# A change to a kernel

A Trainium2 kernel in raw Bass. Each change is traced through the code before it is run; then its result is given, and at the end why.

## The inputs

The reference program's inputs, by name, type and shape:

~~~text
x: float32 [64, 64, 256]
ctx_2048: float32 [64, 64, 256]
mask_BxS2_ff1: float32 [64, 64]
g_xattn: float32 [2]
g_ffn: float32 [2]
L0_xattn_Wq: float32 [64, 64]
L0_xattn_bq: float32 [64]
L0_xattn_Wk: float32 [64, 64]
L0_xattn_bk: float32 [64]
L0_xattn_Wv: float32 [64, 64]
L0_xattn_bv: float32 [64]
L0_xattn_Wo: float32 [64, 64]
L0_xattn_bo: float32 [64]
L0_ffn_router_w: float32 [256, 8]
L0_ffn_gate_proj: float32 [8, 256, 128]
L0_ffn_up_proj: float32 [8, 256, 128]
L0_ffn_down_proj: float32 [8, 128, 256]
L1_xattn_Wq: float32 [256, 256]
L1_xattn_bq: float32 [256]
L1_xattn_Wk: float32 [256, 256]
L1_xattn_bk: float32 [256]
L1_xattn_Wv: float32 [256, 256]
L1_xattn_bv: float32 [256]
L1_xattn_Wqf: float32 [64, 16]
L1_xattn_Wkf: float32 [64, 16]
L1_xattn_Wo: float32 [256, 256]
L1_xattn_bo: float32 [256]
L1_ffn_ln_w: float32 [256]
L1_ffn_ff_ln_w: float32 [256]
L1_ffn_wq: float32 [256, 2048]
L1_ffn_wk: float32 [256, 512]
L1_ffn_wv: float32 [256, 512]
L1_ffn_wo: float32 [2048, 256]
L1_ffn_wg: float32 [256, 16]
L1_ffn_w1: float32 [16, 256, 256]
L1_ffn_w3: float32 [16, 256, 256]
L1_ffn_w2: float32 [16, 256, 256]
~~~

## The kernel

This version passes the check below. Parts that the changes do not touch are left out, as marked.

~~~python
from contextlib import ExitStack
import numpy as np
import concourse.bass as bass
from concourse import mybir
fp32 = mybir.dt.float32
fp32r = mybir.dt.float32r
ALU = mybir.AluOpType
ACT = mybir.ActivationFunctionType
AX = mybir.AxisListType.X
BATCH, SEQ, DIM = 64, 64, 256
ROWS = BATCH * SEQ
PART = 128
TILES = ROWS // PART
# ... lines 14 to 20 left out
        self.live = not isinstance(k, int) or 0 <= self.n < TILES
    def plus(self, d):
        return Tile(self.k, self.c + d)
def past(eng, sem, count):
    if not (isinstance(count, int) and count <= 0):
        eng.wait_ge(sem, count)
# ... lines 27 to 32 left out
def stage_softmax_attention(nc, x_in, x_out, ctx, c):
    HEADS, GROUPS, KC, T, HALF, PAIRS = 16, 4, 8, 256, 2, 8
# ... lines 35 to 37 left out
    sb = lambda n, s, d=fp32: st.enter_context(nc.sbuf_tensor("soft_" + n, s, d))
    sem = lambda n: nc.alloc_semaphore("soft_" + n)
    with st:
# ... lines 41 to 44 left out
        ident_f, ident = sb("ident_f", [PART, PART]), sb("ident", [PART, PART], fp32r)
# ... lines 46 to 56 left out
        top = sb("top", [PART, 2, HALF, PART], fp32r)
        peak = sb("peak", [PART, 2, T], fp32r)
        vaug = sb("vaug", [PART, 4, HALF, HEADS, 32])
        prob = sb("prob", [PART, 4, 2, 2 * T])
# ... lines 61 to 69 left out
        const_in, zeroed, gate_ready, shift_ready = sem("const_in"), sem("zeroed"), sem("gate"), sem("shift")
        ident_ready, rep_init, bias_mm = sem("ident"), sem("rep_init"), sem("bias_mm")
# ... lines 72 to 78 left out
        b_ready, prob_ready, pv_done, o_out = sem("b"), sem("prob"), sem("pv"), sem("o_out")
# ... lines 80 to 86 left out
        live = lambda n: 0 <= n < TILES
# ... lines 88 to 90 left out
        with nc.Block() as block:
            @block.sync
            def _(sp):
                for dst, src in ((w_in, c["sa_w_in"]), (w_out, c["sa_w_out"]), (cos_t, c["sa_cos"]),
                                 (sin_t, c["sa_sin"]), (cols, c["sa_cols"]), (ident_f, c["ident"])):
                    sp.dma_start(dst[:], src).then_inc(const_in, 16)
# ... lines 97 to 105 left out
                sp.wait_ge(zeroed, 6)
# ... lines 107 to 137 left out
            def _(pool):
                pool.memset(half_neg[:], -0.5).then_inc(zeroed, 1)
                pool.memset(roped[:], 0.0).then_inc(zeroed, 1)
                pool.memset(blank[:], 0.0).then_inc(zeroed, 1)
                pool.memset(top[:].bitcast(fp32), 0.0).then_inc(zeroed, 1)
                pool.memset(vaug[:], 0.0).then_inc(zeroed, 1)
                pool.wait_ge(zeroed, 5)
                pool.memset(vaug[:, :, :, :, KC:2 * KC], 1.0).then_inc(zeroed, 1)
                pool.wait_ge(zeroed, 6)
                pool.wait_ge(rep_init, 1)
                for i in every:
# ... lines 149 to 168 left out
                    if live(n):
# ... lines 170 to 173 left out
                        pool.tensor_tensor(roped[:], by_cos[:], by_sin[:], ALU.add).then_inc(roped_ready, 1)
                        pool.wait_ge(hi_ready, n + 1)
                        pool.tensor_tensor(parts[:, n % 2, 0:4:2, :], roped[:].rearrange("p (n t) -> p n t", n=2),
                                           parts[:, n % 2, 1:4:2, :].bitcast(fp32), ALU.subtract).then_inc(lo_ready, 1)
# ... lines 178 to 182 left out
            def _(act):
                act.wait_ge(const_in, 16 * NCONST)
                act.wait_ge(zeroed, 6)
# ... lines 186 to 189 left out
                def exp(i, k):
                    if live(i):
                        act.wait_ge(b_ready, PAIRS * i + k + 1)
                        past(act, pv_done, GROUPS * i + k // 2 - 1)
                        act.activation(prob[:, k % 4, :, :], p_b[:].rearrange("p (h s) -> p h s", h=2), ACT.Exp
                                       ).then_inc(prob_ready, 1)
# ... lines 196 to 240 left out
            def _(dve):
                dve.wait_ge(const_in, 16 * NCONST)
                dve.wait_ge(zeroed, 6)
                dve.tensor_copy(ident[:], ident_f[:]).then_inc(ident_ready, 1)
# ... lines 245 to 248 left out
                def rope(n, rotated):
# ... lines 250 to 254 left out
                    for s in range(2):
                        b = 2 * s + int(rotated)
                        dve.scalar_tensor_tensor(out=out[:, s * T:(s + 1) * T], in0=p_x[1][:, s * T:(s + 1) * T],
                                                 scalar=cols[:, b:b + 1], in1=table[:, s * T:(s + 1) * T],
                                                 op0=ALU.add, op1=ALU.mult).then_inc(done, 1)
# ... lines 260 to 271 left out
                for i in every:
# ... lines 273 to 288 left out
                    if live(new):
                        dve.wait_ge(rstd_ready, new + 1)
                        past(dve, qkrot_ready, new - 1)
                        dve.tensor_scalar(xn[:, new % 2, :], xt[:, new % RING, :], mv[:, 0:1], rstd[:],
                                          ALU.subtract, ALU.mult).then_inc(xn_ready, 1)
# ... lines 294 to 302 left out
            def _(pe):
                pe.wait_ge(const_in, 16 * NCONST)
# ... lines 305 to 336 left out
                def values(i, g):
                    if not live(i):
                        return
                    pe.wait_ge(prob_ready, PAIRS * i + 2 * g + 2)
# ... lines 341 to 441 left out
CHUNK = 512
# ... lines 443 to 449 left out
def stage_experts(nc, name, x_in, x_out, w_gate, w_up, w_down, c, EXPERTS, HIDDEN, TOP, norm, skip=None):
    KC = DIM // PART
# ... lines 452 to 467 left out
    sem = lambda n: nc.alloc_semaphore(f"{name}_{n}")
    xs_rows = c["moe_rows"]
    ys_rows = [nc.dram_tensor(f"{name}_ys_rows{h}", (SLOTS, DIM), fp32, kind="Internal").ap() for h in range(HALVES)]
    with st:
        def sb(n, s, d=fp32, of=st):
            return of.enter_context(nc.sbuf_tensor(f"{name}_{n}", s, d))
# ... lines 474 to 489 left out
        ident, router = sb("ident", [PART, PART]), sb("router", [PART, KC, EXPERTS])
# ... lines 491 to 508 left out
        p_s, p_rank, p_count, p_map = p_y, p_gu[0], p_gu[1], p_at[0]
        const_in, zeroed, gate_ready = sem("const_in"), sem("zeroed"), sem("gate")
# ... lines 511 to 514 left out
        t_ready, ht_ready, s_ready, score_out = sem("t"), sem("ht"), sem("s"), sem("score_out")
# ... lines 516 to 532 left out
        with nc.Block() as block:
            @block.sync
            def _(sp):
# ... lines 536 to 548 left out
                for dst, src in consts:
                    sp.dma_start(dst[:], src).then_inc(const_in, 16)
# ... lines 551 to 588 left out
            def _(pool):
                pool.memset(score[:], LOWEST).then_inc(zeroed, 1)
                pool.memset(taken[:], LOWEST).then_inc(zeroed, 1)
                for r in run:
                    pool.memset(r[:], 0.0).then_inc(zeroed, 1)
                pool.memset(half_neg[:], -0.5).then_inc(zeroed, 1)
                pool.wait_ge(zeroed, 5)
# ... lines 596 to 625 left out
            def _(act):
                act.wait_ge(const_in, 16 * NCONST)
                act.activation(gate[:], g_col[:], ACT.Tanh).then_inc(gate_ready, 1)
                act.wait_ge(zeroed, 5)
                def keep(j):
                    act.wait_ge(s_ready, j + 1)
# ... lines 632 to 635 left out
                def scores(h):
# ... lines 637 to 673 left out
            def _(dve):
                stats_done, routed, sums = Ticks(), Ticks(), Ticks()
                dve.wait_ge(zeroed, 5)
                dve.wait_ge(const_in, 16 * NCONST)
# ... lines 678 to 697 left out
                def scale(g):
                    dve.wait_ge(rstd_ready, g + 1)
                    for t in range(GRP * g, GRP * (g + 1)):
# ... lines 701 to 703 left out
                        else:
                            dve.tensor_scalar(hn[:, t, :], hn[:, t, :], mv[:, t, 0:1], rstd[:, t:t + 1],
                                              ALU.subtract, ALU.mult).then_inc(hn_ready, 1)
                def choose(h):
# ... lines 708 to 721 left out
                    dve.tensor_reduce(count[:], picked[:].rearrange("p t e -> p e t"), AX, ALU.add).then_inc(count_ready, 1)
                def share(h):
# ... lines 724 to 726 left out
                    dve.tensor_reduce(wsum[:], weight[:], AX, ALU.add).then_inc(route, routed.one())
# ... lines 728 to 737 left out
                def place(h):
# ... lines 739 to 743 left out
                    dve.tensor_reduce(blocks_of[:], above, AX, ALU.add).then_inc(route, routed.one())
# ... lines 745 to 747 left out
                    while d < EXPERTS:
                        dve.wait_ge(route, routed.n)
                        dve.tensor_tensor(run[1 - now][:, PAD:], run[now][:, PAD:],
                                          run[now][:, PAD - d:PAD + EXPERTS - d], ALU.add).then_inc(route, routed.one())
                        now, d = 1 - now, 2 * d
                    dve.wait_ge(route, routed.n)
                    dve.tensor_tensor(base[:], run[now][:, PAD:], blocks_of[:], ALU.subtract).then_inc(route, routed.one())
# ... lines 755 to 758 left out
                    dve.tensor_reduce(passed[:], ended[:], AX, ALU.add).then_inc(passed_ready, 1)
# ... lines 760 to 771 left out
                def match(h):
                    same = left[:, :, 0:EXPERTS]
                    for k in range(TOP):
# ... lines 775 to 779 left out
                        dve.tensor_reduce(wk[:, HT * h:HT * (h + 1), k], same, AX, ALU.add).then_inc(route, routed.one())
# ... lines 781 to 790 left out
                place(0)
# ... lines 792 to 795 left out
                for e in range(EXPERTS):
                    dve.wait_ge(whi_ready, e + 1)
                    dve.tensor_tensor(w_lo[:, e, :, :], raw[:, e % RAWS, :, :], w_hi[:, e, :, :].bitcast(fp32), ALU.subtract
                                      ).then_inc(wlo_ready, 1)
                choose(1)
                place(1)
                share(1)
                match(1)
                def combine(t):
                    dve.wait_ge(xd_in[t % 3], (32 if norm == "rms" else 16) * (t // 3 + 1))
                    dve.wait_ge(yg_in[t % 2], 16 * TOP * (t // 2 + 1))
                    row = xd[:, t % 3, :]
                    for k in range(TOP):
                        past(dve, added, sums.n if k else 0)
                        op = dve.scalar_tensor_tensor(out=row, in0=yg[:, t % 2, k, :], scalar=wk[:, t, k:k + 1], in1=row,
                                                      op0=ALU.mult, op1=ALU.add)
                        if norm == "layer" and k == TOP - 1:
# ... lines 813 to 815 left out
                    if norm == "rms":
                        dve.wait_ge(gate_ready, 1)
                        dve.wait_ge(added, sums.n)
                        dve.scalar_tensor_tensor(out=row, in0=row, scalar=gate[:], in1=sk[:, t % 3, :],
                                                 op0=ALU.mult, op1=ALU.add).then_inc(final, 1)
                for b in range(-2, ALL + 1):
                    if b + 2 < ALL:
                        dve.wait_ge(xhi_ready, b + 3)
                        past(dve, gu_mm, b + 1)
                        dve.tensor_tensor(xt_lo[:, b % 2, :, :], p_t[b % 2][:, 0:DIM].rearrange("p (k t) -> p k t", k=KC),
                                          xt_hi[:, b % 2, :, :].bitcast(fp32), ALU.subtract).then_inc(xlo_ready, 1)
# ... lines 827 to 837 left out
                    if t is not None:
# ... lines 839 to 842 left out
            def _(pe):
                pe.wait_ge(const_in, 16 * NCONST)
                def route_scores(j):
                    pe.wait_ge(ht_ready, j + 1)
                    past(pe, score_out, j - 1)
                    for t in range(2):
                        for k in range(KC):
                            mm = pe.matmul(p_s[j % 2][:, t * EXPERTS:(t + 1) * EXPERTS],
                                           ht[:, t * DIM + k * PART:t * DIM + (k + 1) * PART], router[:, k, :],
                                           start=(k == 0), stop=(k == KC - 1))
                    mm.then_inc(s_ready, 1)
                def scores(h):
                    for j in range(PAIRS * h, PAIRS * (h + 1)):
                        pe.wait_ge(hn_ready, 2 * j + 2)
                        past(pe, ht_ready, j - 1)
                        for t in range(2):
                            for k in range(KC):
                                mm = pe.transpose(p_t[j % 2][:, t * DIM + k * PART:t * DIM + (k + 1) * PART],
                                                  hn[:, 2 * j + t, k * PART:(k + 1) * PART], ident[:])
# ... lines 862 to 865 left out
                def ranks(h):
# ... lines 867 to 870 left out
                    for t in range(HT - 1):
                        rest = HT - 1 - t
                        mm = pe.matmul(ranks_[:, t + 1:, :], ones[:],
                                       picked[:, t:t + 1, :].to_broadcast([PART, rest, EXPERTS]),
# ... lines 875 to 877 left out
                    pe.matmul(p_map[0:1, 0:BLOCKS], passed[:], ident[:, 0:BLOCKS], start=True, stop=True
                              ).then_inc(map_ready, 1)
                scores(0)
                ranks(0)
                scores(1)
# ... lines 883 to 886 left out
                def turn_rows(b):
                    pe.wait_ge(xs_in[b % 3], 16 * (b // 3 + 1))
                    past(pe, xlo_ready, b - 1)
                    for k in range(KC):
                        mm = pe.transpose(p_t[b % 2][:, k * PART:(k + 1) * PART], xs[:, b % 3, k * PART:(k + 1) * PART],
                                          ident[:])
# ... lines 893 to 903 left out
                def turn_act(b):
                    pe.wait_ge(act_ready, b + 1)
                    past(pe, at_ready, b - 1)
                    for m in range(MC):
                        mm = pe.transpose(p_at[b % 2][:, m * PART:(m + 1) * PART],
                                          act_f[:, b % 2, m * PART:(m + 1) * PART], ident[:])
# ... lines 910 to 931 left out
def _layout_experts(a):
# ... lines 933 to 935 left out
    return {"ident": np.eye(128, dtype=f),
# ... lines 937 to 942 left out
def stage_linear_attention(nc, x_in, x_out, ctx, c):
    KC, TPC, HEADS, HC, F = 2, CHUNK // PART, 16, 16, 64
    PAIRS, HALF = HEADS // 2, 4
# ... lines 946 to 948 left out
    sb = lambda n, s, d=fp32: st.enter_context(nc.sbuf_tensor(f"la_{n}", s, d))
    sem = lambda n: nc.alloc_semaphore(f"la_{n}")
    with st:
# ... lines 952 to 954 left out
        ident, cols, mask = sb("ident", [PART, PART]), sb("cols", [PART, 8]), sb("mask", [PART, TILES])
# ... lines 956 to 961 left out
        t_hi, t_lo = (sb(n, [PART, 2, 2, KC, CHUNK], fp32r) for n in ("t_hi", "t_lo"))
        qk_hi, qk_lo = (sb(n, [PART, 2, 4, CHUNK], fp32r) for n in ("qk_hi", "qk_lo"))
        qf = sb("qf", [PART, 2, PAIRS, CHUNK])
# ... lines 965 to 970 left out
        bank = lambda n: st.enter_context(nc.psum_tensor(f"la_{n}", [PART, CHUNK], fp32))
        p_t, p_k, p_v, p_kv, p_q, p_y = (bank(n) for n in ("ptt", "pk", "pv", "pkv", "pq", "py"))
        p_p = [bank(f"pp{i}") for i in range(2)]
        const_in, zeroed, gate_ready = sem("const_in"), sem("zeroed"), sem("gate")
# ... lines 975 to 986 left out
        def live(ch):
            return not isinstance(ch.k, int) or 0 <= ch.n < CHUNKS
# ... lines 989 to 1007 left out
        with nc.Block() as block:
            @block.sync
            def _(sp):
                for dst, name in ((raw, "la_w"), (w_out, "la_w_out"), (ident, "ident"), (cols, "la_cols"),
                                  (mask, "la_mask"), (bv, "la_bv"), (bo, "la_bo")):
                    sp.dma_start(dst[:], c[name]).then_inc(const_in, 16)
# ... lines 1014 to 1034 left out
            def _(pool):
                pool.memset(half_neg[:], -0.5).then_inc(zeroed, 1)
                pool.memset(vb[:], 0.0).then_inc(zeroed, 1)
                pool.memset(kv[:], 0.0).then_inc(zeroed, 1)
                pool.wait_ge(zeroed, 3)
                for b in range(2):
                    pool.memset(vb[64 * b:64 * b + 64, :, :, b, :, HC:E], 1.0).then_inc(zeroed, 1)
# ... lines 1042 to 1048 left out
            def _(act):
                act.wait_ge(const_in, 16 * 7)
# ... lines 1051 to 1083 left out
            def _(dve):
                dve.wait_ge(const_in, 16 * 7)
                dve.wait_ge(whi_ready, 1)
                dve.tensor_tensor(w_lo[:], raw[:], w_hi[:].bitcast(fp32), ALU.subtract).then_inc(wlo_ready, 1)
                dve.wait_ge(gate_ready, 1)
                dve.wait_ge(zeroed, 5)
# ... lines 1090 to 1098 left out
                def normalise(ch):
                    dve.wait_ge(rstd_ready, ch.n + 1)
                    past(dve, t_ready, TPC * ch.n)
                    for t in range(TPC):
                        dve.tensor_scalar(hn[:, t, :], rows[:, ch.slot, 0, t, :], mv[:, t, 0:1], rstd[:, t:t + 1],
                                          ALU.subtract, ALU.mult).then_inc(hn_ready, 1)
                def chunk_step(ch):
                    new = ch.plus(1)
                    for t in range(TPC):
                        now, r1, r2, r4 = Row(ch, t), Row(ch, t - 1), Row(ch, t - 2), Row(ch, t - 4)
                        for half in range(2):
                            if now.live:
                                dve.wait_ge(kf_mm, 2 * now.n + half + 1)
                                past(dve, kv_mm, 2 * (now.n - 1))
                                dve.tensor_scalar(kf[:, now.slot, half * CHUNK:(half + 1) * CHUNK], p_k[:], 0.0,
                                                  mask[:, bass.ds(now.n, 1)], ALU.max, ALU.mult).then_inc(kf_ready, 1)
# ... lines 1115 to 1121 left out
                            if now.live and half == 0:
                                dve.wait_ge(v_mm, now.n + 1)
                                for b in range(2):
                                    p = slice(64 * b, 64 * b + 64)
                                    dve.tensor_tensor(vb[p, now.slot, :, b, :, 0:HC],
                                                      p_v[p, 0:DIM].rearrange("p (a h e) -> p a h e", a=PAIRS, h=2),
                                                      bv[p].rearrange("p (a h e) -> p a h e", a=PAIRS, h=2), ALU.add
# ... lines 1129 to 1131 left out
                            for m in due(t, half, *TRANSPOSE) if live(new) else ():
                                dve.wait_ge(thi_ready, TPC * new.n + m + 1)
                                at = slice(m * PART, (m + 1) * PART)
                                dve.tensor_tensor(t_lo[:, new.slot, :, :, at],
                                                  p_t[:].rearrange("p (x k t) -> p x k t", x=2, k=KC),
                                                  t_hi[:, new.slot, :, :, at].bitcast(fp32), ALU.subtract
                                                  ).then_inc(tlo_ready, 1)
                            for m in due(t, half, *QK) if live(new) else ():
                                dve.wait_ge(qkhi_ready, 4 * new.n + m + 1)
                                dve.scalar_tensor_tensor(out=qk_lo[:, new.slot, m, :], in0=p_p[m % 2][:],
                                                         scalar=cols[:, m:m + 1],
                                                         in1=qk_hi[:, new.slot, m, :].bitcast(fp32),
                                                         op0=ALU.add, op1=ALU.subtract).then_inc(qklo_ready, 1)
                            if r4.live and half == 1:
# ... lines 1146 to 1148 left out
                                dve.tensor_tensor(y[:], p_y[:, DIM:2 * DIM], bo[:], ALU.add).then_inc(y_ready, 1)
                                dve.wait_ge(y_ready, r4.n + 1)
                                dve.wait_ge(xr_s[r4.slot], 16 * (r4.turn + 1))
                                dve.scalar_tensor_tensor(out=xo[:, r4.slot, :], in0=y[:], scalar=gate[:],
                                                         in1=xr[:, r4.slot, :], op0=ALU.mult, op1=ALU.add).then_inc(xo_ready, 1)
                            if r2.live:
# ... lines 1155 to 1165 left out
                                for p, src in batches:
                                    dve.tensor_tensor(on[p, r2.slot, half * PART:(half + 1) * PART].rearrange("p (a h e) -> p a h e", a=HALF, h=2),
                                                      src[:, :, :, 0:HC],
                                                      rden[p, :, :].unsqueeze(3).to_broadcast([64, HALF, 2, HC]),
# ... lines 1170 to 1172 left out
            def _(pe):
                pe.wait_ge(const_in, 16 * 7)
                pe.wait_ge(wlo_ready, 1)
                pe.wait_ge(zeroed, 5)
# ... lines 1177 to 1188 left out
                def chunk_step(ch):
                    new = ch.plus(1)
                    for t in range(TPC):
                        now, r1, r2, r3, r4 = (Row(ch, t - d) for d in range(5))
                        for half in range(2):
                            if now.live:
# ... lines 1195 to 1198 left out
                                products(p_k[:], [(qk_hi[:, ch.slot, 2 + half, tok], qk_lo[:, ch.slot, 2 + half, tok],
                                                   w_hi[:, WFK:WFK + CHUNK], w_lo[:, WFK:WFK + CHUNK])]
# ... lines 1201 to 1221 left out
                            for m in due(t, half, *TRANSPOSE) if live(new) else ():
# ... lines 1223 to 1226 left out
                                for k in range(KC):
                                    at = slice(k * PART, (k + 1) * PART)
                                    pe.transpose(p_t[:, k * PART:(k + 1) * PART], hn[:, m, at], ident[:])
                                    mm = pe.transpose(p_t[:, DIM + k * PART:DIM + (k + 1) * PART],
                                                      rows[:, new.slot, 1, m, at], ident[:])
# ... lines 1232 to 1267 left out
                        if r3.live:
# ... lines 1269 to 1271 left out
                            for k in range(KC):
                                mm = pe.transpose(p_y[:, k * PART:(k + 1) * PART],
                                                  on[:, r3.slot, k * PART:(k + 1) * PART], ident[:])
                            mm.then_inc(ot_mm, 1)
                program(pe, chunk_step)
def _layout_linear_attention(a):
# ... lines 1278 to 1291 left out
    mask = np.ascontiguousarray(np.asarray(a["mask_BxS2_ff1"]).reshape(TILES, PART).T)
    return {"la_w": np.ascontiguousarray(np.concatenate([block(wq.T), block(wk.T), block(wv.T)] + feats, 1)),
            "la_w_out": np.ascontiguousarray(wo.T.reshape(2, PART, DIM).transpose(1, 0, 2)),
            "la_cols": cols, "la_mask": mask, "la_bv": np.tile(bv, (PART, 1)), "la_bo": np.tile(bo, (PART, 1)),
            "ident": np.eye(PART, dtype=f)}
QHEADS, KVHEADS, HD, RQ = 32, 8, 64, 4
def stage_causal_attention(nc, x_in, z_out, c):
    KC, PAIRS, TPC, M5 = 2, 4, CHUNK // PART, RQ + 1
    PIECE = 1024
    WQ, WK, WV, WO, WEND = 0, 4096, 5120, 6144, 10240
    PIECES = WEND // PIECE
    UNITS = CHUNKS * PAIRS
    STEPS = 2 * UNITS
    SPC = 2 * PAIRS
    st = ExitStack()
    sb = lambda n, s, d=fp32: st.enter_context(nc.sbuf_tensor(f"ca_{n}", s, d))
# ... lines 1308 to 1315 stand in the diff
        stats, mv = sb("stats", [PART, TPC, 6]), sb("mv", [PART, TPC, 2])
        var_eps, rstd = sb("var_eps", [PART, TPC]), sb("rstd", [PART, TPC])
        hn = sb("hn", [PART, TPC, DIM])
        ht_hi, ht_lo = (sb(n, [PART, 2, KC, CHUNK], fp32r) for n in ("ht_hi", "ht_lo"))
        q_f, q_swap = sb("q_f", [PART, 2, CHUNK]), sb("q_swap", [PART, 2, CHUNK])
        qk = sb("qk", [PART, 2, M5, CHUNK])
        qk_flat = qk[:].rearrange("p s m t -> p (s m t)")
        RAWS = 2 * M5 * CHUNK // PIECE
        raw = [qk_flat[:, n * PIECE:(n + 1) * PIECE] for n in range(RAWS)]
        v, vs = (sb(n, [PART, 2, TPC, KVHEADS * HD]) for n in ("v", "vs"))
        sm = sb("sm", [PART, 2, 2 * CHUNK])
        top, sums, rsum = (sb(n, [PART, 16]) for n in ("top", "sums", "rsum"))
        pt = sb("pt", [PART, 2, CHUNK])
        ot_hi, ot_lo = (sb(n, [PART, 2, RQ, 2 * PART], fp32r) for n in ("ot_hi", "ot_lo"))
# ... lines 1330 to 1336 stand in the diff
        stat, square, var_ready, rstd_ready = sem("stat"), sem("square"), sem("var"), sem("rstd")
        z_ready, hn_ready = sem("z"), sem("hn")
        t_ready, hthi_ready, htlo_ready = sem("t"), sem("hthi"), sem("htlo")
        pp_ready, qf_ready, cos_done, sin_done = sem("pp"), sem("qf"), sem("cos"), sem("sin")
# ... lines 1341 to 1347 stand in the diff
        y_ready, zn_ready = sem("y"), sem("zn")
        stored = [sem(f"stored{i}") for i in range(2)]
        NCONST = 7
        def step_of(n):
            return n // SPC, n % SPC
        live = lambda n: 0 <= n < STEPS
# ... lines 1354 to 1359 left out
        def fresh(n, place):
            ch, j = step_of(n)
            return ch + 1 if j == place and 0 <= ch + 1 < CHUNKS else None
        with nc.Block() as block:
            @block.sync
            def _(sp):
                for dst, name in ((ident, "ident"), (mask, "ca_mask"), (cos_q, "ca_cos_q"),
                                  (sin_q, "ca_sin_q"), (cos_k, "ca_cos_k"), (sin_k, "ca_sin_k"),
                                  (norm_w, "ca_norm_w")):
                    sp.dma_start(dst[:], c[name]).then_inc(const_in, 16)
# ... lines 1370 to 1381 left out
                for n in steps:
# ... lines 1383 to 1390 left out
                    new = fresh(n, 7)
                    if new is not None:
                        sp.wait_ge(v_ready, TPC * (new + 1))
                        past(sp, pv_ready, SPC * (new - 1))
                        for h in range(2):
                            sp.dma_start(vs[HD * h:HD * h + HD, new % 2, :, :], v[HD * (1 - h):HD * (1 - h) + HD, new % 2, :, :]
# ... lines 1397 to 1402 left out
                    new = fresh(n, 2)
                    if new is not None and new >= 1:
# ... lines 1405 to 1408 left out
            def _(pool):
                pool.memset(half_neg[:], -0.5).then_inc(zeroed, 1)
                pool.wait_ge(zeroed, 1)
                def root(ch, norm):
                    pool.wait_ge(var_ready, 2 * ch + norm)
                    pool.tensor_tensor(rstd[:], var_eps[:], half_neg[:], ALU.pow).then_inc(rstd_ready, 1)
                def add(u, m):
                    p = M5 * u + m
                    pool.wait_ge(cos_done, p + 1)
                    pool.wait_ge(sin_done, p + 1)
# ... lines 1419 to 1431 stand in the diff
                        pool.wait_ge(rsum_ready, n + 1)
# ... lines 1433 to 1438 stand in the diff
            def _(act):
                for n in range(PIECES):
                    act.wait_ge(raw_in[n % RAWS], 16 * (n // RAWS + 1))
                    act.activation(w_hi[:, n * PIECE:(n + 1) * PIECE], raw[n % RAWS], ACT.Copy).then_inc(whi_ready, 1)
                def fetch(u, m):
# ... lines 1444 to 1453 left out
                for n in steps:
# ... lines 1455 to 1458 left out
                    if live(n):
                        act.wait_ge(sm_ready, n + 1)
                        act.activation(sm[:, n % 2, :], sm[:, n % 2, :], ACT.Exp).then_inc(prob_ready, 1)
# ... lines 1462 to 1466 left out
                    new = fresh(n, 5)
                    if new is not None:
# ... lines 1469 to 1472 left out
                    for place in (6, 7):
                        new = fresh(n, place)
                        if new is not None:
                            for t in (2 * place - 12, 2 * place - 11):
# ... lines 1477 to 1481 left out
                    if live(n - 1):
                        for rho in range(2):
                            act.wait_ge(pv_ready, n)
                            past(act, y_ready, n - 2)
                            act.activation(ot_hi[:, (n - 1) % 2, rho:RQ:2, :].rearrange("p r (t q) -> p r t q", t=2),
                                           p_o[rho][:].rearrange("p (t r q) -> p r t q", t=2, r=2), ACT.Copy
                                           ).then_inc(othi_ready, 1)
# ... lines 1489 to 1496 stand in the diff
                    dve.tensor_tensor(w_lo[:, at], raw[n % RAWS], w_hi[:, at].bitcast(fp32), ALU.subtract
                                      ).then_inc(wlo_ready, 1)
                def statistics(ch, norm):
                    at = 4 * TPC * ch + 2 * TPC * (norm - 1)
                    if norm == 1:
# ... lines 1502 to 1511 left out
                    if norm == 2:
                        dve.tensor_tensor(var_eps[:], mv[:, :, 0], mv[:, :, 0], ALU.mult).then_inc(square, 1)
                        dve.wait_ge(square, 2 * ch + 1)
                        dve.tensor_tensor(var_eps[:], var_eps[:], var, ALU.add).then_inc(square, 1)
# ... lines 1516 to 1518 left out
                def normalise(ch, norm):
                    dve.wait_ge(rstd_ready, 2 * ch + norm)
                    for t in range(TPC):
                        rows = z[:, ch % 2, t, :]
                        if norm == 1:
                            dve.tensor_scalar(rows, rows, mv[:, t, 0:1], rstd[:, t:t + 1],
                                              ALU.subtract, ALU.mult).then_inc(z_ready, 1)
# ... lines 1526 to 1530 left out
                def rope(u, m, swapped_halves):
# ... lines 1532 to 1536 left out
                    else:
                        dve.wait_ge(qf_ready, p + 1)
                        src, tab, out, done = q_f[:, s, :], (cos_q, cos_k), qk[:, u % 2, m, :], cos_done
                        if m == 0:
                            past(dve, s_ready, 2 * (u - 1))
                    dve.tensor_tensor(out.rearrange("p (b s) -> p b s", s=SEQ), src.rearrange("p (b s) -> p b s", s=SEQ),
                                      tab[int(m == RQ)][:].unsqueeze(1).to_broadcast([PART, CHUNK // SEQ, SEQ]),
                                      ALU.mult).then_inc(done, 1)
                for n in steps:
                    ch, j = step_of(n)
                    now = projected(n)
# ... lines 1548 to 1560 stand in the diff
                        dve.wait_ge(prob_ready, n + 1)
                        dve.tensor_reduce(sums[:], groups(sm[:, n % 2, :]), AX, ALU.add).then_inc(sum_ready, 1)
                        dve.wait_ge(sum_ready, n + 1)
                        past(dve, pn_ready, n)
                        dve.reciprocal(rsum[:], sums[:]).then_inc(rsum_ready, 1)
                    for u, m in now[0:1]:
# ... lines 1567 to 1569 left out
                    if j < 2 and 1 <= ch <= CHUNKS:
# ... lines 1571 to 1573 left out
                        dve.tensor_tensor(rows, p_y[h][:].rearrange("p (t d) -> p t d", t=2), rows, ALU.add
                                          ).then_inc(zn_ready, 1)
                    for place, norm in ((3, 1), (4, 2)):
                        new = fresh(n, place)
                        if new is not None:
                            statistics(new, norm)
# ... lines 1580 to 1583 left out
                    for place, norm in ((3, 1), (4, 2)):
                        new = fresh(n, place)
                        if new is not None:
                            normalise(new, norm)
                    new = fresh(n, 5)
                    if new is not None:
                        for h in range(2):
                            dve.wait_ge(hthi_ready, 2 * new + h + 1)
                            at = slice(2 * h * PART, (2 * h + 2) * PART)
                            dve.tensor_tensor(ht_lo[:, new % 2, :, at], p_t[:].rearrange("p (k t) -> p k t", k=KC),
                                              ht_hi[:, new % 2, :, at].bitcast(fp32), ALU.subtract).then_inc(htlo_ready, 1)
                    if live(n - 1):
                        for rho in range(2):
                            dve.wait_ge(othi_ready, 2 * (n - 1) + rho + 1)
                            at = ot_hi[:, (n - 1) % 2, rho:RQ:2, :].rearrange("p r (t q) -> p r t q", t=2)
                            dve.tensor_tensor(ot_lo[:, (n - 1) % 2, rho:RQ:2, :].rearrange("p r (t q) -> p r t q", t=2),
                                              p_o[rho][:].rearrange("p (t r q) -> p r t q", t=2, r=2), at.bitcast(fp32),
                                              ALU.subtract).then_inc(otlo_ready, 1)
                    for u, m in now[2:]:
                        rope(u, m, True)
# ... lines 1604 to 1610 stand in the diff
                        mm = pe.matmul(out, x, y, start=start and n == 0, stop=stop and n == len(todo) - 1)
                    return mm
                def project(u, m):
                    p = M5 * u + m
                    ch, kp = u // PAIRS, u % PAIRS
                    if p == 0:
# ... lines 1617 to 1622 left out
                    if m == RQ - 1 and kp == 0:
                        pe.wait_ge(v_ready, TPC * ch + 2)
                    width = QHEADS * HD if m < RQ else KVHEADS * HD
                    at = WQ + (RQ * kp + m) * PART if m < RQ else WK + kp * PART
# ... lines 1627 to 1630 left out
                def project_values(ch, t):
# ... lines 1632 to 1635 left out
                    tok = slice(t * PART, (t + 1) * PART)
                    products(p_p[:], [(ht_hi[:, ch % 2, k, tok], ht_lo[:, ch % 2, k, tok],
                                       w_hi[:, WV + k * CHUNK:WV + (k + 1) * CHUNK],
                                       w_lo[:, WV + k * CHUNK:WV + (k + 1) * CHUNK])
                                      for k in range(KC)]).then_inc(v_mm, 1)
                def score(n):
# ... lines 1642 to 1651 stand in the diff
                            for s in range(2):
                                for b in range(2):
# ... lines 1654 to 1660 stand in the diff
                        return
                    pe.wait_ge(pn_ready, n + 1)
                    past(pe, pt_ready, 2 * n + t)
                    past(pe, htlo_ready, min(2 * ((n + 1) // SPC + ((n + 1) % SPC > 5)), 2 * CHUNKS) if t == 0 else 0)
                    for s in range(2):
                        for r in range(2):
                            at = s * CHUNK + t * 2 * PART + r * PART
                            mm = pe.transpose(p_t[:, (2 * s + r) * PART:(2 * s + r + 1) * PART],
                                              sm[:, n % 2, at:at + PART], ident[:])
                    mm.then_inc(pt_mm, 1)
                def values(n):
# ... lines 1672 to 1680 left out
                    for t in range(2):
                        for b in range(2):
                            for rho in range(2):
                                for s in range(2):
                                    rows, at = slice(HD * rho, HD * rho + HD), (2 * kp + s) * HD
                                    quarter = lambda a: a.rearrange("p (t r b q) -> p t r b q", t=2, r=2, b=2)
                                    mm = pe.matmul(quarter(p_o[rho][HD * s:HD * s + HD, :])[:, t, :, b, :],
                                                   (v if rho == b else vs)[rows, ch % 2, 2 * h + t, at:at + HD],
                                                   pt[rows, t, :].rearrange("p (s r b q) -> p s r b q", s=2, r=2, b=2)[:, s, :, b, :],
                                                   start=True, stop=True, tile_position=(HD * rho, HD * s))
                    mm.then_inc(pv_ready, 1)
                def project_out(n, t):
# ... lines 1693 to 1701 left out
                    mm = products(p_y[h][:, t * DIM:(t + 1) * DIM],
                                  [(ot_hi[:, n % 2, r, tok], ot_lo[:, n % 2, r, tok],
                                    w_hi[:, WO + (RQ * kp + r) * DIM:WO + (RQ * kp + r + 1) * DIM],
                                    w_lo[:, WO + (RQ * kp + r) * DIM:WO + (RQ * kp + r + 1) * DIM]) for r in range(RQ)],
# ... lines 1706 to 1708 left out
                for n in steps:
# ... lines 1710 to 1720 left out
                    new = fresh(n, 5)
                    if new is not None:
                        for h in range(2):
# ... lines 1724 to 1726 left out
                            for t in range(2):
                                for k in range(KC):
                                    mm = pe.transpose(p_t[:, k * DIM + t * PART:k * DIM + (t + 1) * PART],
                                                      hn[:, 2 * h + t, k * PART:(k + 1) * PART], ident[:])
                            mm.then_inc(t_ready, 1)
                    project_out(n - 2, 0)
                    for place in (6, 7):
                        new = fresh(n, place)
                        if new is not None:
                            for t in (2 * place - 12, 2 * place - 11):
# ... lines 1737 to 1739 left out
def _layout_causal_attention(a):
    f = np.float32
    half = HD // 2
    inv = f(1.0) / f(150000.0) ** (np.arange(half, dtype=f) / f(half))
    ang = (np.arange(SEQ, dtype=f)[:, None] * inv).T
    cos = np.tile(np.cos(ang).astype(f), (4, 1))
    sin = np.tile(np.concatenate([-np.sin(ang), np.sin(ang)]).astype(f), (2, 1))
    scale = f(1 / np.sqrt(HD))
    mask = np.tile(np.where(np.tril(np.ones((64, 64), bool)), 0, -1e30).astype(f), (2, 1))
    wq, wk, wv, wo = (np.asarray(a[f"L1_ffn_w{n}"]) for n in "qkvo")
    block = lambda w: w.reshape(2, PART, -1).transpose(1, 0, 2).reshape(PART, -1)
    wq = wq.reshape(DIM, 4, 2, RQ, HD).transpose(0, 1, 3, 2, 4).reshape(DIM, -1)
    wo = wo.reshape(4, 2, RQ, HD, DIM).transpose(0, 2, 1, 3, 4).reshape(16, PART, DIM).transpose(1, 0, 2)
    w = np.concatenate([block(wq), block(wk), block(wv), wo.reshape(PART, -1)], 1)
    return {"ca_w": np.ascontiguousarray(w), "ca_mask": mask, "ca_cos_q": cos * scale,
            "ca_sin_q": sin * scale, "ca_cos_k": cos, "ca_sin_k": sin,
            "ca_norm_w": np.tile(np.asarray(a["L1_ffn_ln_w"]), (PART, 1)), "ident": np.eye(PART, dtype=f)}
# ... lines 1757 to 1770 left out
def kernel(**inputs):
# ... lines 1772 to 1789 left out
    return r.results[0]["out_0"].reshape(BATCH, SEQ, DIM)
~~~

## The check

Each version is built for the chip and then run in the instruction-level simulator with its race detector on. The run must end, and the outputs must be finite and agree with the reference within bounds. A version can fail by a data race, a semaphore race, a deadlock, NaN or inf, wrong values, a read of memory that it has not written, or a refusal by the build. The simulator fills memory that was never written with NaN and refuses most reads of bytes that still belong to an earlier tile.

## Change 1, to the kernel above

~~~diff
--- before.py
+++ after.py
@@ -1308,8 +1308,7 @@
     sem = lambda n: nc.alloc_semaphore(f"ca_{n}")
     with st:
         w_hi, w_lo = (sb(n, [PART, WEND], fp32r) for n in ("w_hi", "w_lo"))
-        ident, ident_r = sb("ident", [PART, PART]), sb("ident_r", [PART, PART], fp32r)
-        mask, mask_r = sb("mask", [PART, SEQ]), sb("mask_r", [PART, SEQ], fp32r)
+        ident, mask = sb("ident", [PART, PART]), sb("mask", [PART, SEQ])
         cos_q, sin_q, cos_k, sin_k = (sb(n, [PART, SEQ]) for n in ("cos_q", "sin_q", "cos_k", "sin_k"))
         norm_w, half_neg = sb("norm_w", [PART, DIM]), sb("half_neg", [PART, TPC])
         z = sb("z", [PART, 2, TPC, DIM])
@@ -1330,7 +1329,7 @@
         bank = lambda n, w=1: st.enter_context(nc.psum_tensor(f"ca_{n}", [PART, w * CHUNK], fp32))
         p_s, p_p, p_t = bank("ps", 2), bank("pp"), bank("p_t")
         p_o, p_y = [bank(f"po{i}") for i in range(2)], [bank(f"py{i}") for i in range(2)]
-        const_in, zeroed, const_r = sem("const_in"), sem("zeroed"), sem("const_r")
+        const_in, zeroed = sem("const_in"), sem("zeroed")
         raw_in = [sem(f"raw{i}") for i in range(RAWS)]
         whi_ready, wlo_ready = sem("whi"), sem("wlo")
         x_loaded = [sem(f"x{i}") for i in range(2)]
@@ -1341,7 +1340,8 @@
         swapped = [sem(f"swap{i}") for i in range(2)]
         qk_ready, v_mm, v_ready = sem("qk"), sem("v_mm"), sem("v")
         vs_in = [sem(f"vs{i}") for i in range(2)]
-        s_ready, top_ready, sm_ready, prob_ready = sem("s"), sem("top"), sem("sm"), sem("prob")
+        s_ready, masked_ready, top_ready = sem("s"), sem("masked"), sem("top")
+        sm_ready, prob_ready = sem("sm"), sem("prob")
         sum_ready, rsum_ready, pn_ready = sem("sum"), sem("rsum"), sem("pn")
         pt_mm, pt_ready = sem("pt_mm"), sem("pt")
         pv_ready, othi_ready, otlo_ready = sem("pv"), sem("othi"), sem("otlo")
@@ -1419,13 +1419,12 @@
                     pool.tensor_tensor(qk[:, u % 2, m, :], qk[:, u % 2, m, :], q_swap[:, p % 2, :], ALU.add
                                        ).then_inc(qk_ready, 1)
                 for n in steps:
-                    new = fresh(n, 3)
-                    if new is not None:
-                        root(new, 1)
-                    new = fresh(n, 4)
-                    if new is not None:
-                        root(new, 2)
                     now = projected(n)
+                    if live(n):
+                        pool.wait_ge(top_ready, n + 1)
+                        scores = sm[:, n % 2, :].rearrange("p (g k) -> p g k", k=SEQ)
+                        pool.tensor_tensor(scores, scores, top[:].unsqueeze(2).to_broadcast([PART, 16, SEQ]), ALU.subtract
+                                           ).then_inc(sm_ready, 1)
                     for u, m in now[0:1]:
                         add(u, m)
                     if live(n):
@@ -1433,6 +1432,10 @@
                         probs = sm[:, n % 2, :].rearrange("p (g k) -> p g k", k=SEQ)
                         pool.tensor_tensor(probs, probs, rsum[:].unsqueeze(2).to_broadcast([PART, 16, SEQ]), ALU.mult
                                            ).then_inc(pn_ready, 1)
+                    for place, norm in ((3, 1), (4, 2)):
+                        new = fresh(n, place)
+                        if new is not None:
+                            root(new, norm)
                     for u, m in now[1:]:
                         add(u, m)
             @block.scalar
@@ -1489,8 +1492,6 @@
             @block.vector
             def _(dve):
                 dve.wait_ge(const_in, 16 * NCONST)
-                dve.tensor_copy(ident_r[:], ident[:]).then_inc(const_r, 1)
-                dve.tensor_copy(mask_r[:], mask[:]).then_inc(const_r, 1)
                 for n in range(PIECES):
                     dve.wait_ge(whi_ready, n + 1)
                     at = slice(n * PIECE, (n + 1) * PIECE)
@@ -1548,13 +1549,13 @@
                     groups = lambda a: a.rearrange("p (g k) -> p g k", k=SEQ)
                     if live(n):
                         dve.wait_ge(s_ready, n + 1)
-                        past(dve, sm_ready, n)
-                        dve.tensor_reduce(top[:], groups(p_s[:]), AX, ALU.max).then_inc(top_ready, 1)
-                        dve.wait_ge(top_ready, n + 1)
                         past(dve, pt_mm, 2 * (n - 1))
                         dve.tensor_tensor(groups(sm[:, n % 2, :]), groups(p_s[:]),
-                                          top[:].unsqueeze(2).to_broadcast([PART, 16, SEQ]), ALU.subtract
-                                          ).then_inc(sm_ready, 1)
+                                          mask[:].unsqueeze(1).to_broadcast([PART, 16, SEQ]), ALU.add
+                                          ).then_inc(masked_ready, 1)
+                        dve.wait_ge(masked_ready, n + 1)
+                        past(dve, sm_ready, n)
+                        dve.tensor_reduce(top[:], groups(sm[:, n % 2, :]), AX, ALU.max).then_inc(top_ready, 1)
                     for u, m in now[0:1]:
                         rope(u, m, False)
                     if live(n):
@@ -1604,7 +1605,6 @@
             @block.tensor
             def _(pe):
                 pe.wait_ge(const_in, 16 * NCONST)
-                pe.wait_ge(const_r, 2)
                 def products(out, pairs, start=True, stop=True):
                     todo = [xy for lh, ll, rh, rl in pairs for xy in ((lh, rh), (lh, rl), (ll, rh))]
                     for n, (x, y) in enumerate(todo):
@@ -1642,10 +1642,7 @@
                     u, h = n // 2, n % 2
                     if h == 0:
                         pe.wait_ge(qk_ready, M5 * (u + 1))
-                    past(pe, sm_ready, n)
-                    for s in range(2):
-                        pe.matmul(p_s[:, s * CHUNK:(s + 1) * CHUNK].rearrange("p (g k) -> p g k", k=SEQ), ident_r[:],
-                                  mask_r[:].unsqueeze(1).to_broadcast([PART, 8, SEQ]), start=True, stop=False)
+                    past(pe, masked_ready, n)
                     for t in range(2):
                         for r in range(RQ):
                             at = (t * RQ + r) * SEQ
@@ -1654,7 +1651,7 @@
                                     rows, tok = slice(HD * s, HD * s + HD), (2 * h + t) * PART + b * SEQ
                                     mm = pe.matmul(p_s[SEQ * b:SEQ * b + SEQ, s * CHUNK + at:s * CHUNK + at + SEQ],
                                                    qk[rows, u % 2, r, tok:tok + SEQ], qk[rows, u % 2, RQ, tok:tok + SEQ],
-                                                   start=False, stop=(t == 1 and r == RQ - 1), tile_position=(HD * s, SEQ * b))
+                                                   start=True, stop=True, tile_position=(HD * s, SEQ * b))
                     mm.then_inc(s_ready, 1)
                 def turn(n, t):
                     if not live(n):
~~~

### Trace

1. Hunks in order.
- SBUF: `ident_r` and `mask_r` go; `ident` and `mask` stay fp32.
- Semaphores: `const_r` goes, `masked_ready` arrives.
- Pool: it gains a subtract of `top` from `sm[:, n % 2]` that increments `sm_ready`. `root` moves behind the `rsum` multiply.
- Vector preamble: two copies into the `_r` tiles go.
- Vector loop: it adds `mask` to `p_s` into `sm`, then reduces `top` from `sm`.
- Tensor: the wait on `const_r` goes, the mask matmuls go, the guard becomes `past(pe, masked_ready, n)`, and the score matmuls become `start=True, stop=True`.

2. Do the removed names still have printed users? `ident_r` and `mask_r` were read only in the mask matmul, which is deleted. `const_r` was waited on only by the tensor queue, which keeps `pe.wait_ge(const_in, 16 * NCONST)` for `ident`. The vector queue also waits on all seven constant loads before it reads `mask`. Left-out lines cannot be checked for stray uses.

3. Does PSUM still get every score byte? For each s (one bank of `p_s`) and each b (64 partitions), `at = (t * RQ + r) * SEQ` runs over 0, 64, ..., 448. That is 8 blocks of 64 columns, so all 512 columns on all 128 partitions are written. The mask matmul is not needed as an initialiser.

4. Can `start=True` on one block destroy another? The Trainium skill's PSUM page states that `first_mm` clears bits over bank × quadrants, never data. Each output block now comes from one matmul instruction with K = 64, and nothing adds to it later. Block (t=0, r=0) keeps its data when (t=0, r=1) clears the bits. `values` in the printed code uses the same flags with tile positions. Row tile `HD * s` goes with bank s, so row tiles 0 and 64 never share a bank; column tiles b use disjoint partitions. No row-tile conflict appears.

5. Is `p_s` reuse ordered? score(0) has no guard. score(1) waits for `masked_ready >= 1`, raised by the vector add for n=0, which is now the only reader of `p_s`. For n=9 the guard is 9, met when adds 0 to 8 have finished. The reduction reads `sm`, so it needs no PSUM guard. The vector add waits for `s_ready >= n + 1` before reading.

6. Is `sm` slot reuse ordered? At n=0 and n=1 the slots are fresh. At n=2 the add writes slot 0 after `pt_mm >= 2`. Turns (0,0) and (0,1) raise it to 2, and each waited for `pn_ready >= 1`. So Pool's multiply and the transposes of step 0 are over. The multiply waited for `rsum_ready`, behind `sum_ready` and `prob_ready`, so the sum and Exp are over too. At n=10 the wait is 18, which is turn 8 complete. The last step follows the same formula.

7. Within a step, is the chain complete? The add raises `masked_ready`. The vector queue waits for n + 1 before reducing, which covers the same-engine read. The reduction raises `top_ready`. Pool waits for n + 1 and subtracts in place; that wait also covers the add's write and the reduction's read of `sm`. `sm_ready` n + 1 then releases Exp. Each of these semaphores has one incrementing instruction per step, so no wait can be met by a different increment.

8. Can `top` be overwritten while Pool reads it? At step n the reduction follows `past(dve, sm_ready, n)`. For n=1 this requires one subtraction, that of step 0; for n=2 it requires two. Closed by that line.

9. Are the new operands legal? Pool touches `sm` and `top`, both SBUF fp32, never PSUM. Its `to_broadcast([PART, 16, SEQ])` operand has the form of the `rsum` operand beside it. The vector add has one PSUM input and one SBUF input. `mask` is [128, 64], unsqueezed at dim 1 to [128, 16, 64], matching the g, k grouping. The consecutive Pool instructions on `sm`, subtract and multiply, are separated by Exp, the sum and `rsum_ready`.

10. Are the values equal? The host mask repeats 64 query rows twice, and partition `SEQ * b + q` gets row q. The old product was identity-transposed times mask, the same matrix. Adding -1e30 to a finite score gives about -1e30, and the diagonal is never masked, so `top` stays finite. Masked entries then give Exp of about -1e30, that is 0, and the sum is at least 1. Pool computes `scores - top` in the right operand order.

11. Does the new handoff to Pool close a cycle? The vector queue at step n waits for `prob_ready`, which needs Exp n, which needs Pool's subtract n. Ahead of that subtract Pool must have finished step n-1: its subtract, the add of `now[0]`, the multiply, a possible `root`, and the adds of `now[1:]`. Their waits are on `top_ready`, `cos_done`, `sin_done`, `rsum_ready` and `var_ready`, all produced by vector instructions of step n-1. A left-out part of `now[1:]` is assumed to sit in that step, as the printed `now[2:]` does. The vector queue at step n is already beyond them.

12. Would `root` block now? Take n = 3, where chunk 1 is fresh at place 3. Pool subtracts, adds `now[0]`, multiplies after `rsum_ready >= 4`, then waits for `var_ready >= 3`. The vector queue does the reduction, cos, the sum, the reciprocal, the `now[0:1]` block, and `statistics(1, 1)` before `normalise` waits for `rstd_ready >= 3`. Nothing in the printed part between needs the root. Step n = 4 is alike, with `var_ready >= 4`. In the startup, n = -5 and -4 give chunk 0; `live(n)` is false, so Pool skips both score operations and reaches `root`. Had `root` stayed in front, subtract 3 would wait for statistics behind `prob_ready`; the move avoids that.

13. Does moving `root` loosen `rstd` or `var_eps`? It is still gated by `var_ready` and still followed by the `rstd_ready` wait. It runs later than before, so no order it had is lost. The adds of `now[1:]` now follow it, yet `var_ready` needs only statistics, which the printed order does not put behind those adds.

14. Does the tensor queue gain a cycle? score(n) needs adds up to n-1 on the vector queue, the same step distance as the old subtract. The vector add waits for turn n-2 as the old subtract did. The order in lines 1710 to 1720 is left out, but neither distance changed. SBUF shrinks, so no space problem arises.

15. Weighing: data order, flags, values and queue order all close on printed lines. The riskiest new access is Pool's in-place subtract reading `top` while the vector queue moves on; `past(dve, sm_ready, n)` closes it. The remaining doubt is in hidden vector and tensor ordering. The forecast is that the version passes.

Verdict before the run: it passes the check (chance of passing: 90 in 100).

### Result

The version passed the check. It also gave the right result on a Trainium2 chip.

## Why change 1 passed

A near version deadlocked:

~~~text
DeadlockException: Deadlock detected!
simulate(): machine quiescent with 9 timeline(s) still parked — deadlock:
  Core 0: ACT waits for PL, PL waits for DVE, DVE waits for ACT.
  The program has branches, so an instruction said to be still to come may never run.
  Core 0: ACT is stuck at I-22268 (Activation, kernel.py:1466): ca_sm (Sem134) is 3 and must be >= 4. PL I-21444 (TensorTensor, kernel.py:1432) would add 1, but comes 1 instruction after I-21442, where PL is stuck; 60 more instructions would add to it.
[cut]
~~~

From that version to this one:

~~~diff
--- before.py
+++ after.py
@@ -1420,10 +1420,4 @@
                                        ).then_inc(qk_ready, 1)
                 for n in steps:
-                    new = fresh(n, 3)
-                    if new is not None:
-                        root(new, 1)
-                    new = fresh(n, 4)
-                    if new is not None:
-                        root(new, 2)
                     now = projected(n)
                     if live(n):
@@ -1439,4 +1433,8 @@
                         pool.tensor_tensor(probs, probs, rsum[:].unsqueeze(2).to_broadcast([PART, 16, SEQ]), ALU.mult
                                            ).then_inc(pn_ready, 1)
+                    for place, norm in ((3, 1), (4, 2)):
+                        new = fresh(n, place)
+                        if new is not None:
+                            root(new, norm)
                     for u, m in now[1:]:
                         add(u, m)
~~~

The change makes Pool's subtract part of the softmax chain: Exp waits for `sm_ready`, and the vector queue reaches `statistics` only after `dve.wait_ge(prob_ready, n + 1)`. Pool must therefore not wait for `var_ready` before it subtracts.

At n = 3, `fresh(3, 3)` gives chunk 1, so `root(1, 1)` waits for `var_ready >= 3`. The near version placed this wait ahead of the subtract. Its message shows the ring: ACT waits for PL, PL for DVE, DVE for ACT. `ca_sm` is 3 and must be 4, so subtracts 0 to 2 were done and number 3 was missing. The Pool instruction that would add 1, I-21444, stands just after I-21442, where PL is stuck. That this is the wait of `root(1, 1)` is likely; the message does not name its semaphore.

Here the loop `for place, norm in ((3, 1), (4, 2)):` stands after the subtract and the `rsum` multiply. Exp, the sum and the reciprocal can finish, the vector queue reaches `statistics`, and `normalise` then finds its root. In the kernel before the change the early root was safe because DVE itself did the subtract and raised `sm_ready`. The deciding rule comes from the code, with each queue meeting its waits in program order; the message confirms it.

The trace in hindsight. Step 12 decided it: it traced n = 3 with `var_ready >= 3` and described the ring that the near version's message reports.

Step 13 is false in "no order it had is lost". `root` used to precede the add of `now[0:1]` and the `rsum` multiply; it now follows both. Neither reads `rstd` or `var_eps`, so the loss is harmless.

Steps 11 and 14 rested on left-out rope and tensor lines, steps 12 and 13 on the left-out end of `statistics`, and step 2 on unseen uses of the removed names. The result settles those doubts for this build and simulator run. The chip result was right as well. Step 15 named the `top` overwrite as the riskiest access; no run removes its guard, so that is not run.

To carry over. When an operation moves to another engine's queue and joins a chain that a third engine waits on, check every wait ahead of it on the new queue for one that only the end of that chain, or work queued behind it, can meet, at the steps where that wait and the operation both appear.
